# A change to a kernel

A Trainium2 kernel in raw Bass. Each change is traced through the code before it is run; then its result is given, and at the end why.

## The inputs

From the reference program:

~~~python
kernel_name = 'mk_seq_postln_d1_jaxref_r8_d2a42f'
~~~

The reference program's inputs, by name, type and shape:

~~~text
L0_attn_x: float32 [16, 256, 128]
L0_attn_Wq: float32 [128, 128]
L0_attn_Wk: float32 [32, 128]
L0_attn_Wv: float32 [32, 128]
L0_attn_Wg: float32 [32, 128]
L0_attn_Wo: float32 [128, 128]
L0_attn_q_gain: float32 [16]
L0_attn_lambda_param: float32 [16]
L0_ffn_cn_w1: float32 [128, 128]
L0_ffn_cn_b1: float32 [128]
L0_ffn_cn_w2: float32 [128, 64]
L0_ffn_cn_b2: float32 [64]
L0_ffn_cn_w3: float32 [64, 32]
L0_ffn_cn_b3: float32 [32]
L0_ffn_cn_w4: float32 [32, 1]
L0_ffn_cn_b4: float32 [1]
L0_ffn_gc_w1: float32 [128, 64]
L0_ffn_gc_b1: float32 [64]
L0_ffn_gc_w2: float32 [64, 32]
L0_ffn_gc_b2: float32 [32]
L0_ffn_gc_w3: float32 [32, 1]
L0_ffn_gc_b3: float32 [1]
L0_ffn_adaptive_range: float32 [1]
~~~

## The kernel

This version passes the check below. Parts that the changes do not touch are left out, as marked.

~~~python
import concourse.bass as bass
from concourse import mybir
from contextlib import ExitStack
F32 = mybir.dt.float32
BF16 = mybir.dt.bfloat16
I32 = mybir.dt.int32
ALU = mybir.AluOpType
ACT = mybir.ActivationFunctionType
AX = mybir.AxisListType
BATCH, SEQ, DIM = 16, 256, 128
HEADS, G, HD = 16, 4, 8
R = HEADS // G
HALF = HD // 2
T = SEQ // 128
# ... lines 15 to 18 left out
OUTROW = HALF + 1
PAD = 3 * OUTROW
# ... lines 21 to 23 left out
CYCLES = 3
TOK = BATCH * SEQ
# ... lines 26 to 37 left out
EARLY_PAD = OUTROW
EARLY_WIDTH = EARLY_PAD + 32
BLOCKS = len(KINDS) * R * 2
def reach(eng, sem, n):
    if not isinstance(n, int) or n > 0:
        eng.wait_ge(sem, n)
# ... lines 44 to 49 stand in the diff
        def sb(name, shape, dt=F32):
            return ctx.enter_context(nc.sbuf_tensor(name, shape, dt))
        def ps(name, shape, dt=F32):
            return ctx.enter_context(nc.psum_tensor(name, shape, dt))
        def sem(name):
            return ctx.enter_context(nc.semaphore(name))
        ident = sb("ident", [128, 128])
# ... lines 57 to 75 left out
        xT_in = [sb(f"xT_in{p}", [128, SEQ]) for p in range(2)]
# ... lines 77 to 120 left out
        X0 = sb("X0", [128, TOK])
        xsum = sb("xsum", [128, BATCH])
        X = sb("X", [128, TOK])
        Y = sb("Y", [128, TOK])
        cn_w1 = sb("cn_w1", [128, 128])
        cn_w2 = sb("cn_w2", [128, 64])
        cn_w3 = sb("cn_w3", [128, 64])
# ... lines 128 to 130 left out
        cn_b3 = sb("cn_b3", [128, 1])
# ... lines 132 to 144 left out
        local_gain = sb("local_gain", [128, 1])
        gain_diag = sb("gain_diag", [128, 128])
# ... lines 147 to 151 left out
        ratio = sb("ratio", [128, BATCH])
        h1 = sb("h1", [128, 4 * 512])
        h2 = sb("h2", [128, 2 * 512])
        h3 = sb("h3", [128, 512])
        coup = sb("coup", [128, 4, 512])
        cY = sb("cY", [128, 4, 512])
        f_stats = sb("f_stats", [128, 8, 4, 6])
        f_mom = sb("f_mom", [128, 8, 4, 2])
        f_var = sb("f_var", [128, 8, 4])
        f_rstd = sb("f_rstd", [128, 8, 4])
        f_shift = sb("f_shift", [128, 8, 4])
# ... lines 163 to 173 stand in the diff
                 "proj_done qkvg_ready gate_ready values_ready early_values_ready "
                 "square_done sum_sq_done sum_eps_done bits_step_done estimate_ready root_step_done rstd_ready turned_done rotated_done roped_done "
                 "part0_done rest1_done part1_done parts_ready gain_step_done bounded_ready ident16_ready early_ones_ready "
                 "block_part_done block_scored block_max_done max_step_done max_parts_ready "
                 "q0_turned_max q1_turned_max q0_ready_max q1_ready_max "
# ... lines 179 to 181 left out
                 "zeros_done powers_ready w_out_step_done gains_ready g1_done hg1_ready g2_done hg2_ready g3_done tanh_g_ready steady_done ratio_ready first_Y_loaded "
                 "h3_done gelu3_done "
                 "gain_diag_ready sums_ready turned_back f_stats_done f_moments_done f_var_done f_rstd_done f_shift_done result_ready last_ready").split()
        n_ = {n: sem(n) for n in names}
# ... lines 186 to 191 left out
        gelu1_done = [sem(f"gelu1_done{c}") for c in range(2)]
        h2_done = [sem(f"h2_done{c}") for c in range(2)]
        gelu2_done = [sem(f"gelu2_done{c}") for c in range(2)]
        z_done = [sem(f"z_done{j}") for j in range(4)]
        tanh_done = [sem(f"tanh_done{j}") for j in range(4)]
        cY_done = [sem(f"cY_done{j}") for j in range(4)]
        X_done = [sem(f"X_done{j}") for j in range(4)]
        Y_loaded = [[sem(f"Y_loaded{h}{j}") for j in range(4)] for h in range(2)]
        stored = [sem(f"stored{c}") for c in range(4)]
        block = ctx.enter_context(nc.Block())
# ... lines 202 to 209 left out
        def cycles(half_cycle):
            for u in range(2, 2 * CYCLES):
                half_cycle(u, u % 2)
        @block.sync
        def _(sp):
            sp.dma_start(gain[:, :], A["gain"]).then_inc(n_["gain_loaded"], 16)
            sp.dma_start(w_proj[:, :], A["w_proj"]).then_inc(n_["w_proj_loaded"], 16)
            sp.dma_start(xT_in[0][:, :], A["xT"][0]).then_inc(xT_loaded[0], 16)
            sp.dma_start(trig[:, :, :, :], A["trig"]).then_inc(n_["trig_loaded"], 16)
            sp.dma_start(ident[:, :], A["ident"]).then_inc(n_["ident_future_loaded"], 16)
            sp.dma_start(future_in[:, :, :], A["future"]).then_inc(n_["ident_future_loaded"], 16)
            sp.dma_start(xT_in[1][:, :], A["xT"][1]).then_inc(xT_loaded[1], 16)
            for tile, name in ((sel_s, "sel_s"), (lam, "lam"), (w_o0, "w_o0"), (w_o1, "w_o1")):
                sp.dma_start(tile[:, :], A[name]).then_inc(n_["w_out_loaded"], 16)
            for p in range(2):
                sp.dma_start(x_res[p][:, :, :], A["x"][p].rearrange("(t p) d -> p t d", p=128)).then_inc(res_loaded[p], 16)
            def load_projected(n, p):
                src = A["xT"][bass.ds(n + 2, 1)].rearrange("o d s -> d (o s)")
                sp.wait_ge(n_["proj_done"], n + 1)
                sp.dma_start(xT_in[p][:, :], src).then_inc(xT_loaded[p], 16)
            def load_residual(n, p):
# ... lines 231 to 239 stand in the diff
                sp.wait_ge(n_["X0_ready"], count * 2)
                reach(sp, n_["first_Y_loaded"], (count - 1) * 32)
                sp.dma_start(to_low, of_high).then_inc(n_["first_Y_loaded"], 16)
                sp.dma_start(to_high, of_low).then_inc(n_["first_Y_loaded"], 16)
            load_projected(0, 0)
# ... lines 245 to 250 left out
            with sp.Fori(2, BATCH // 2 - 1) as i:
                load_projected(sp.snap(i * 2), 0)
                load_residual(sp.snap(i * 2 - 2), 0)
                load_projected(sp.snap(i * 2 + 1), 1)
                load_residual(sp.snap(i * 2 - 1), 1)
                swap_first(sp.snap(i * 512 - 512), i)
            sp.wait_ge(n_["zeros_ready"], 2)
            loads = [(cn_w1[:, :], "cn_w1"), (cn_w2[:, :], "cn_w2"), (cn_w3[0:64, 0:32], "cn_w3"),
                     (cn_w3[64:128, 32:64], "cn_w3"), (cn_b1[:, :], "cn_b1"), (cn_b2[:, :], "cn_b2"),
                     (cn_b3[:, :], "cn_b3"), (cn_b4[:, 0:1], "cn_b4"), (gc_w1[:, :], "gc_w1"), (gc_w2[:, :], "gc_w2"),
# ... lines 261 to 263 left out
            for dst, name in loads:
                sp.dma_start(dst, A[name]).then_inc(n_["ffn_loaded"], 16)
            load_residual(BATCH - 4, 0)
            load_residual(BATCH - 3, 1)
            swap_first(512 * (BATCH // 2 - 2), BATCH // 2 - 1)
# ... lines 269 to 286 stand in the diff
                reach(pe, n_["qkvg_ready"], b)
                reach(pe, n_["summed_done"], b - 3)
                pe.wait_ge(xT_loaded[p], (half_b + 1) * 16)
                for t in range(T):
                    mm = pe.matmul(MA[:, t * PROJ:(t + 1) * PROJ], xT_in[p][:, t * 128:(t + 1) * 128], w_proj[:, :],
                                   start=True, stop=True)
                mm.then_inc(n_["proj_done"], 1)
            def turn_queries(b, t, parts_in="parts_ready", turned="turned"):
                pe.wait_ge(n_[parts_in], b + 1)
                if t == 1:
                    reach(pe, n_["heads_done"], b - 1)
                bank = (MC16, MB16)[t]
                for n in range(R * 2):
                    u = (t * R * 2 + n) * G
                    mm = pe.transpose(bank[:, n * 128:(n + 1) * 128],
# ... lines 302 to 311 left out
            def group_rows(g):
                return slice(32 * g, 32 * g + 32)
            def blocks_for_maximum(b, p):
# ... lines 315 to 317 left out
                for k, (kt, qt) in enumerate(KINDS):
                    for n in range(R * 2):
# ... lines 320 to 322 left out
                        bank = (MB, MC)[n % 2]
                        for g in range(G):
                            cols = bank[:, g * 128:(g + 1) * 128]
# ... lines 326 to 328 left out
                            mm = pe.matmul(cols, qT[p][group_rows(g), qt, r, s, :], kT[p][group_rows(g), kt, s, :],
                                           start=True, stop=k not in DIAGONAL)
                            if k in DIAGONAL:
                                mm = pe.matmul(cols, ident16[:, :], future16[:, qt, :], start=False, stop=True)
# ... lines 333 to 335 left out
            def halves(t):
                return slice(EDGE * t, EDGE * t + EDGE)
            def one_edge(rows, n):
                return ident16[rows, rows].rearrange("p (o n) -> p o n", o=1).broadcast_to([EDGE, n, EDGE])
            def past_scores(p, bank, s, h):
                for j in range(2):
                    rows = group_rows(2 * h + j)
                    q = qT[p][rows, 1, :, s, :].rearrange("p r (e n) -> p r e n", e=2)[:, :, ::-1, :]
                    mm = pe.matmul(bank[:, j, :], kT[p][rows, 0, s, :], q, start=True, stop=True)
                return mm
            def late_scores(p, bank, s, h):
                def part(t, keys, masked):
                    for j in range(2):
                        rows = group_rows(2 * h + j)
                        mm = pe.matmul(bank[halves(keys), j, t * 256:(t + 1) * 256], kT[p][rows, t, s, halves(keys)],
                                       qT[p][rows, t, :, s, halves(1 - t)], start=True, stop=not masked)
                    return mm
                for t in range(T):
                    part(t, 1 - t, True)
                for t in range(T):
                    for j in range(2):
                        rows = halves((j + h) % 2)
# ... lines 358 to 362 left out
            def early_scores(p, bank, h):
                for s in range(2):
                    for t in range(T):
                        for j in range(2):
                            rows = group_rows(2 * h + j)
                            pe.matmul(bank[halves(t), j, s * 256:(s + 1) * 256], kT[p][rows, t, s, halves(t)],
                                      qT[p][rows, t, :, s, halves(t)], start=s == 0, stop=False)
                for t in range(T):
                    for j in range(2):
                        rows = halves((j + h) % 2)
# ... lines 373 to 375 left out
            def scores(b, p, n, general):
# ... lines 377 to 385 left out
                bank = S[n % 2]
# ... lines 387 to 393 left out
            def weigh(b, p, m):
# ... lines 395 to 403 left out
                if m < 2:
                    at = PAD - OUTROW * (2 + s)
# ... lines 406 to 408 left out
                elif m < 4:
                    for t in range(T):
                        at = PAD - OUTROW * (2 * t + s)
# ... lines 412 to 415 left out
                else:
                    for s in range(2):
                        at = EARLY_PAD - OUTROW * s
# ... lines 419 to 443 left out
            def turn_x1(b, bank=MB):
                pe.wait_ge(n_["x1_ready"], b + 1)
                for t in range(T):
                    mm = pe.transpose(bank[:, t * 128:(t + 1) * 128], x1[:, t, :], ident[:, :])
                mm.then_inc(n_["x1_turned"], 1)
            def attend(b, p, half_b, general):
                first, second, last = (isinstance(b, int) and b == n for n in (0, 1, BATCH - 1))
# ... lines 451 to 453 left out
                if not first:
# ... lines 455 to 461 left out
                if not first and not second:
# ... lines 463 to 467 left out
                if not first:
# ... lines 469 to 474 left out
                if not first:
# ... lines 476 to 480 left out
                if not first:
# ... lines 482 to 503 left out
            def dense1(u, h, first, *blocks):
                for j in blocks:
# ... lines 506 to 508 left out
                    elif c == 0:
                        pe.wait_ge(gelu2_done[j], u)
                    else:
                        pe.wait_ge(gelu1_done[1], u)
                    if not first:
# ... lines 514 to 521 stand in the diff
            def dense2(u, c):
                pe.wait_ge(gelu1_done[c], u + 1)
                pe.wait_ge(gelu1_done[0], u + 1)
                bank = S[0][:, c, :]
                for j in range(2):
                    mm = pe.matmul(bank[64 * j:64 * j + 64, :], cn_w2[:, :], h1[:, (2 * c + j) * 512:(2 * c + j + 1) * 512],
                                   start=True, stop=True)
                mm.then_inc(h2_done[c], 1)
# ... lines 530 to 539 stand in the diff
                if u >= 1:
                    for j in range(1, 4):
                        pe.wait_ge(tanh_done[j], u)
                else:
                    pe.wait_ge(n_["summed_done"], BATCH)
# ... lines 545 to 547 left out
                for j in range(4):
                    rows = slice(32 * j, 32 * j + 32)
                    pe.matmul(Z_BANKS[j], cn_w4[rows, :], h3[rows, :], start=True, stop=True).then_inc(z_done[j], 1)
            def global_net(h, layer):
                bank = O
                if layer == 1:
                    if h == 1:
                        pe.wait_ge(tanh_done[2], 1)
                    pe.wait_ge(n_["xsum_ready"], 8 * (h + 1))
                    pe.matmul(bank[0:64, 0:8], gc_w1[:, :], xsum[:, 8 * h:8 * h + 8], start=True, stop=True).then_inc(n_["g1_done"], 1)
                elif layer == 2:
                    pe.wait_ge(n_["hg1_ready"], h + 1)
                    pe.matmul(bank[0:32, 0:8], gc_w2[:, :], hg1[:, :], start=True, stop=True).then_inc(n_["g2_done"], 1)
                else:
                    pe.wait_ge(n_["hg2_ready"], h + 1)
                    pe.matmul(bank[:, 0:8], gc_w3[:, :], hg2[:, :], start=True, stop=True).then_inc(n_["g3_done"], 1)
            def half_cycle(u, h):
                dense1(u, h, False, 0)
                dense3(u - 1)
                dense1(u, h, False, 1)
                spread_z(u - 1)
# ... lines 569 to 594 stand in the diff
            dense1(0, 0, True, 0, 1)
            turn_outputs(last_b)
            turn_x1(last_b - 1, MC)
            dense1(0, 0, True, 2, 3)
            turn_heads(last_b, False)
# ... lines 600 to 605 left out
            turn_x1(last_b, S[1][:, 0, :])
# ... lines 607 to 609 left out
            spread_z(0)
            dense1(1, 1, True, 2, 3)
            global_net(1, 1)
            dense2(1, 0)
            global_net(1, 2)
# ... lines 615 to 625 stand in the diff
            def copy_projection(b, p):
                act.wait_ge(n_["proj_done"], b + 1)
                reach(act, n_["values_ready"], b - 1)
                act.activation(qkvg[p][:, :, :].rearrange("p t c -> p (t c)"), MA[:, 0:T * PROJ], ACT.Copy)\
                   .then_inc(n_["qkvg_ready"], 1)
            def keep_x1(b, bank=MB):
                at = b * SEQ
                act.wait_ge(n_["x1_turned"], b + 1)
                act.activation(X0[:, bass.ds(at, SEQ)], bank[:, 0:SEQ], ACT.Copy).then_inc(n_["X0_ready"], 1)
# ... lines 635 to 638 left out
            def exponentials(b, n):
                kind, s, h = TILES[n]
                act.wait_ge(scores_done[n], b + 1)
                if n % 2 == 0:
                    reach(act, pv_done[n // 2], b)
                pair = slice(2 * h, 2 * h + 2)
                dst = (probs_early[:, pair, :] if kind == EARLY
                       else (probs_past if kind == PAST else probs_late)[:, s, pair, :])
                act.activation(dst, S[n % 2][:, :, :], ACT.Exp).then_inc(exp_done[n], 1)
            def copy_outputs(b):
                for done in pv_done:
                    act.wait_ge(done, b + 1)
                reach(act, n_["o_turned"], b)
                act.activation(o_sb[:, :], O[:, :], ACT.Copy).then_inc(n_["o_ready"], 1)
            def copy_heads(b):
                act.wait_ge(n_["heads_turned"], b + 1)
                reach(act, n_["projected"], b)
                act.activation(headsT[:, :], MA[:, 0:T * 128], ACT.Copy).then_inc(n_["headsT_ready"], 1)
            def attend(b, p, half_b):
                first, second, last = (isinstance(b, int) and b == n for n in (0, 1, BATCH - 1))
# ... lines 659 to 661 left out
                if not first:
# ... lines 663 to 670 left out
                if not first and not second:
# ... lines 672 to 675 left out
                if not first:
# ... lines 677 to 683 left out
            act.activation(ident16[:, :], ident[:, :], ACT.Copy).then_inc(n_["ident16_ready"], 1)
# ... lines 685 to 697 left out
            def global_net(h, layer):
                bank = O
                act.wait_ge(n_[f"g{layer}_done"], h + 1)
                if layer == 1:
                    act.activation(hg1[:, :], bank[0:64, 0:8], ACT.Gelu, bias=gc_b1[:, :], scale=1.0 / SEQ).then_inc(n_["hg1_ready"], 1)
                elif layer == 2:
                    act.activation(hg2[:, :], bank[0:32, 0:8], ACT.Gelu, bias=gc_b2[:, :]).then_inc(n_["hg2_ready"], 1)
                else:
                    act.activation(tanh_g[:, 8 * h:8 * h + 8], bank[:, 0:8], ACT.Tanh, bias=gc_b3[:, 1:2], scale=0.5)\
                       .then_inc(n_["tanh_g_ready"], 1)
            def gelu1(u, c):
# ... lines 709 to 711 left out
                act.activation(h1[:, c * 1024:(c + 1) * 1024], S[c][:, :, :].rearrange("p s n -> p (s n)"),
                               ACT.Gelu, bias=cn_b1[:, :]).then_inc(gelu1_done[c], 1)
            def coupling_tanh(u, *blocks):
                for j in blocks:
                    act.wait_ge(z_done[j], u + 1)
                    if u >= 1:
                        act.wait_ge(cY_done[j], u)
                    act.activation(coup[:, j, :], Z_BANKS[j], ACT.Tanh, bias=cn_b4[:, 1:2], scale=0.5).then_inc(tanh_done[j], 1)
            def gelu2(u, c):
                act.wait_ge(h2_done[c], u + 1)
                if u >= 1:
                    act.wait_ge(n_["h3_done"], u)
                act.activation(h2[:, c * 512:(c + 1) * 512], S[0][:, c, :], ACT.Gelu, bias=cn_b2[:, :])\
                   .then_inc(gelu2_done[c], 1)
            def gelu3(u):
                act.wait_ge(n_["h3_done"], u + 1)
# ... lines 728 to 734 stand in the diff
                coupling_tanh(u - 1, 0, 1, 2)
                gelu1(u, 1)
# ... lines 737 to 749 stand in the diff
            gelu1(0, 0)
            keep_x1(BATCH - 2, MC)
            gelu1(0, 1)
            copy_heads(BATCH - 1)
            gelu2(0, 0)
# ... lines 755 to 757 left out
            keep_x1(BATCH - 1, S[1][:, 0, :])
# ... lines 759 to 766 left out
            coupling_tanh(0, 3)
            gelu2(1, 1)
            global_net(1, 3)
            cycles(half_cycle)
            gelu3(5)
# ... lines 772 to 777 stand in the diff
            dve.memset(one_half[:, :], 1.5)
            for t in range(T):
                for rows in range(T):
                    dve.memset(own_half[EDGE * rows:EDGE * rows + EDGE, t, :, :], 1.0 if rows == t else 0.0)
            dve.memset(minus_half[:, :], -0.5).then_inc(n_["powers_ready"], 1)
            dve.wait_ge(n_["gain_loaded"], 16)
            dve.tensor_tensor(gain_sq[:, :], gain[:, :], gain[:, :], ALU.mult).then_inc(n_["gain_step_done"], 1)
            dve.wait_ge(n_["gain_step_done"], 1)
            dve.tensor_reduce(gain_top[:, :], gain_sq[:, :], AX.X, ALU.max).then_inc(n_["gain_step_done"], 1)
# ... lines 787 to 790 left out
            for t in range(T):
                for s in range(2):
                    for table, c, sign in ((rope_cos, 0, 1.0), (rope_sin, 1, 1.0 - 2.0 * s)):
                        row = trig[:, c, t, :].rearrange("p (o d) -> p o d", o=1)
                        dve.scalar_tensor_tensor(
                            out=table[:, t, 0:HEADS, s, :], in0=row.broadcast_to([128, HEADS, HALF]), scalar=SCALE * sign,
                            in1=gain[:, :].rearrange("p (h o) -> p h o", o=1).broadcast_to([128, HEADS, HALF]),
                            op0=ALU.mult, op1=ALU.mult)
                        last = dve.tensor_scalar(table[:, t, HEADS:, s, :], row.broadcast_to([128, G, HALF]), ROOT * sign, None, ALU.mult)
            last.then_inc(n_["tables_ready"], 1)
            def rotate(b, p):
                x_heads = qkvg[p][:, :, 0:QK].rearrange("p t (n d) -> p t n d", d=HALF)
                dve.wait_ge(n_["qkvg_ready"], b + 1)
                dve.tensor_tensor(square[:, :, :], qkvg[p][:, :, 0:QK], qkvg[p][:, :, 0:QK], ALU.mult).then_inc(n_["square_done"], 1)
                flat = lambda a: a.rearrange("p t h s d -> p t (h s d)")
                dve.tensor_tensor(flat(turned[:, :, :, :, :]), qkvg[p][:, :, 0:QK], flat(rope_cos[:, :, :, :, :]), ALU.mult)
                dve.wait_ge(n_["square_done"], b + 1)
                dve.tensor_reduce(sum_sq[:, :], square[:, :, :].rearrange("p t (h c) -> p (t h) c", c=HD), AX.X, ALU.add)\
                   .then_inc(n_["sum_sq_done"], 1)
                for t in range(T):
                    last = dve.tensor_tensor(turned2[:, t, :, :, :], qkvg[p][:, t, 0:QK].rearrange("p (h s d) -> p h s d", s=2, d=HALF)[:, :, ::-1, :],
                                             rope_sin[:, t, :, :, :], ALU.mult)
                last.then_inc(n_["turned_done"], 1)
                dve.wait_ge(n_["sum_sq_done"], b + 1)
                dve.tensor_scalar(sum_eps[:, :], sum_sq[:, :], HD * RMS_EPS, None, ALU.add).then_inc(n_["sum_eps_done"], 1)
                dve.wait_ge(n_["sum_eps_done"], b + 1)
                dve.tensor_scalar(bits[:, :].bitcast(I32), sum_eps[:, :].bitcast(I32), -0.5, ROOT_BITS, ALU.mult, ALU.add)\
                   .then_inc(n_["bits_step_done"], 1)
                dve.wait_ge(n_["turned_done"], b + 1)
                dve.tensor_tensor(rotated[:, :, :], flat(turned[:, :, :, :, :]), flat(turned2[:, :, :, :, :]), ALU.add)\
                   .then_inc(n_["rotated_done"], 1)
                dve.wait_ge(n_["bits_step_done"], b * 3 + 1)
                dve.tensor_tensor(bits_sq[:, :], bits[:, :], bits[:, :], ALU.mult).then_inc(n_["bits_step_done"], 1)
                dve.wait_ge(n_["bits_step_done"], b * 3 + 2)
                dve.scalar_tensor_tensor(out=bits_step[:, :], in0=bits_sq[:, :], scalar=-0.5, in1=sum_eps[:, :],
                                         op0=ALU.mult, op1=ALU.mult).then_inc(n_["bits_step_done"], 1)
                dve.wait_ge(n_["bits_step_done"], b * 3 + 3)
                dve.scalar_tensor_tensor(out=estimate[0][:, :], in0=bits_step[:, :], scalar=1.5, in1=bits[:, :],
                                         op0=ALU.add, op1=ALU.mult).then_inc(n_["estimate_ready"], 1)
            def normalize_queries(b):
                dve.wait_ge(n_["rotated_done"], b + 1)
                dve.wait_ge(n_["rstd_ready"], b + 1)
                for t in range(T):
                    for lo, hi, at, n in ((0, HEADS, t * R * 2 * G, R * 2), (HEADS, HEADS + G, NQ + t * 2 * G, 2)):
                        last = dve.tensor_tensor(
                            roped[:, at:at + n * G, :].rearrange("p (n g) d -> p g n d", g=G),
                            rotated[:, t, lo * HD:hi * HD].rearrange("p (g n d) -> p g n d", g=G, d=HALF),
                            rstd[:, t, lo:hi, :].rearrange("p h s -> p (h s)").rearrange("p (g n o) -> p g n o", g=G, o=1)
                            .broadcast_to([128, G, n, HALF]), ALU.mult)
                last.then_inc(n_["roped_done"], 1)
            def split(b):
                def slots(lo, n, a, b_, src):
                    dst = parts[:, a:b_, lo:lo + n, :]
                    src = src[:, a:b_, :].rearrange("p u (o d) -> p u o d", o=1)
                    return dst, (src.broadcast_to([128, b_ - a, n, HALF]) if n > 1 else src)
                N = NQ + NK
                dve.wait_ge(n_["roped_done"], b + 1)
                reach(dve, n_["k_turned"], b)
# ... lines 849 to 852 left out
                dve.tensor_tensor(rest1[:, :, :], roped[:, :, :], parts[:, :, 0, :], ALU.subtract).then_inc(n_["rest1_done"], 1)
# ... lines 854 to 876 left out
            def subtract_maximum(b, p):
                for k in range(len(KINDS)):
                    for n in range(R * 2):
                        dve.wait_ge(n_["block_scored"], b * BLOCKS + k * R * 2 + n + 1)
                        dve.tensor_reduce(block_max[:, k, n * G:(n + 1) * G], (MB, MC)[n % 2][:, :].rearrange("p (g n) -> p g n", g=G),
                                          AX.X, ALU.max).then_inc(n_["block_max_done"], 1)
# ... lines 883 to 886 left out
                dve.tensor_scalar(minus_max[:, :], row_max[:, :], -1.0, None, ALU.mult).then_inc(n_["max_step_done"], 1)
# ... lines 888 to 891 left out
                dve.tensor_tensor(row_max[:, :], minus_max[:, :], slot(0), ALU.subtract).then_inc(n_["max_step_done"], 1)
# ... lines 893 to 895 left out
                dve.tensor_tensor(minus_max[:, :], row_max[:, :], slot(1), ALU.subtract).then_inc(n_["max_step_done"], 1)
# ... lines 897 to 901 left out
            def normalize_heads(b):
# ... lines 903 to 907 left out
                for t in range(T):
                    last = dve.tensor_tensor(
# ... lines 910 to 914 left out
            def add_residual(b, p, half_b):
                dve.wait_ge(n_["projected"], b + 1)
                dve.wait_ge(res_loaded[p], (half_b + 1) * 16)
                dve.tensor_tensor(summed[:, :, :].rearrange("p t d -> p (t d)"), MA[:, 0:T * 128],
                                  x_res[p][:, :, :].rearrange("p t d -> p (t d)"), ALU.add).then_inc(n_["summed_done"], 1)
# ... lines 920 to 934 left out
            def sum_x1(b):
                at = b * SEQ
                reach_alone(dve, n_["X0_ready"], b + 1, n_["zeros_ready"])
                dve.tensor_reduce(xsum[:, bass.ds(b, 1)], X0[:, bass.ds(at, SEQ)], AX.X, ALU.add).then_inc(n_["xsum_ready"], 1)
            def attend(b, p, half_b, general):
                first, second, last = (isinstance(b, int) and b == n for n in (0, 1, BATCH - 1))
# ... lines 941 to 953 left out
                if general:
                    if not first:
# ... lines 956 to 960 left out
                if not first and not general:
# ... lines 962 to 964 left out
                if not first and not second:
# ... lines 966 to 968 left out
            def output_weights():
                dve.wait_ge(n_["w_out_loaded"], 64)
                dve.tensor_scalar(mix[:, 0:1], lam[:, :], sel_s[:, 1:2], sel_s[:, 0:1], ALU.mult, ALU.add)
                dve.tensor_scalar(mix[:, 1:2], lam[:, :], sel_s[:, 2:3], sel_s[:, 0:1], ALU.mult, ALU.add).then_inc(n_["w_out_step_done"], 1)
                dve.wait_ge(n_["w_out_step_done"], 1)
                dve.tensor_scalar(w_out[:, :], w_o1[:, :], mix[:, 0:1], None, ALU.mult).then_inc(n_["w_out_step_done"], 1)
                dve.wait_ge(n_["w_out_step_done"], 2)
                dve.scalar_tensor_tensor(out=w_out[:, :], in0=w_o0[:, :], scalar=mix[:, 1:2], in1=w_out[:, :],
                                         op0=ALU.mult, op1=ALU.add).then_inc(n_["w_out_step_done"], 1)
            def attention(general):
# ... lines 979 to 986 left out
                for p in range(2):
                    for t in range(T):
                        at = EARLY_PAD + 2 * OUTROW * t + HALF
                        last = dve.memset(early_values[p][EDGE * t:EDGE * t + EDGE, :, :, at:at + 1], 2.0)
# ... lines 991 to 1000 left out
            def coupling_gains():
                dve.wait_ge(n_["ffn_loaded"], 16 * FFN_LOADS)
                dve.tensor_scalar(global_gain[:, :], arange_in[:, :], 0.7, None, ALU.mult)
                dve.tensor_scalar(gain_raw[:, :], arange_in[:, :], 0.3, None, ALU.mult).then_inc(n_["gains_ready"], 1)
                dve.wait_ge(n_["gains_ready"], 1)
                dve.tensor_scalar(gain_tiny[:, :], gain_raw[:, :], gain_raw[:, :], TINY * TINY, ALU.mult, ALU.is_lt).then_inc(n_["gains_ready"], 1)
                dve.wait_ge(n_["gains_ready"], 2)
                dve.scalar_tensor_tensor(out=gain_kept[:, :], in0=gain_tiny[:, :], scalar=2 * TINY, in1=gain_raw[:, :],
                                         op0=ALU.mult, op1=ALU.add).then_inc(n_["gains_ready"], 1)
                dve.wait_ge(n_["gains_ready"], 3)
                dve.tensor_tensor(local_gain[:, :], gain_kept[:, :], turn_sign[:, :], ALU.mult)
                dve.reciprocal(gain_inverse[:, :], gain_kept[:, :]).then_inc(n_["gains_ready"], 1)
                dve.wait_ge(n_["gains_ready"], 4)
                dve.tensor_scalar(gain_diag[:, :], ident[:, :], local_gain[:, :], None, ALU.mult).then_inc(n_["gain_diag_ready"], 1)
            def steady_ratio(h):
                at = slice(8 * h, 8 * h + 8)
                dve.wait_ge(n_["gains_ready"], 4)
                dve.wait_ge(n_["tanh_g_ready"], h + 1)
                dve.tensor_scalar(steady[:, at], tanh_g[:, at], global_gain[:, :], 0.1, ALU.mult, ALU.add).then_inc(n_["steady_done"], 1)
# ... lines 1020 to 1063 stand in the diff
                dve.scalar_tensor_tensor(out=f_shift[:, f, :], in0=f_mom[:, f, :, 0], scalar=-1.0, in1=f_rstd[:, f, :],
                                         op0=ALU.mult, op1=ALU.mult).then_inc(n_["f_shift_done"], 1)
            last_b = BATCH - 1
            coupling_gains()
            normalize(last_b - 1)
            normalize_heads(last_b)
            sum_x1(last_b - 1)
            add_residual(last_b, 1, BATCH // 2 - 1)
            normalize(last_b)
            sum_x1(last_b)
            steady_ratio(0)
# ... lines 1075 to 1095 stand in the diff
                pool.memset(values[p][:, :, :, :, :], 0.0)
                pool.memset(early_values[p][:, :, :, :], 0.0)
            pool.memset(parts[:, :, :, :], 0.0).then_inc(n_["zeros_done"], 1)
            pool.wait_ge(n_["zeros_done"], 1)
# ... lines 1100 to 1102 left out
            pool.memset(cn_w3[:, :], 0.0).then_inc(n_["zeros_ready"], 1)
            def root(count, mean, eps, shifted, sem_in, sem_mid, out_, sem_out):
                n = shifted.shape[-1]
                pool.wait_ge(sem_in, count)
                pool.tensor_tensor(shifted, mean, eps[:, 0:n], ALU.add).then_inc(sem_mid, 1)
                pool.wait_ge(sem_mid, count)
                pool.tensor_tensor(out_, shifted, minus_half[:, 0:n], ALU.pow).then_inc(sem_out, 1)
            def refine(count):
                steps = 4 * NEWTON
                before = steps * (count - 1)
                done = n_["root_step_done"]
                pool.wait_ge(n_["estimate_ready"], count)
                pool.tensor_tensor(minus_half_sum[:, :], sum_eps[:, :], minus_half[:, :], ALU.mult).then_inc(done, 1)
                for n in range(NEWTON):
                    if n > 0:
                        pool.wait_ge(done, before + 4 * n + 1)
                    y = estimate[n][:, :]
                    pool.tensor_tensor(root_sq[:, :], y, y, ALU.mult).then_inc(done, 1)
                    pool.wait_ge(done, before + 4 * n + 2)
                    pool.tensor_tensor(root_step[:, :], root_sq[:, :], minus_half_sum[:, :], ALU.mult).then_inc(done, 1)
                    pool.wait_ge(done, before + 4 * n + 3)
                    pool.tensor_tensor(root_sq[:, :], root_step[:, :], one_half[:, :], ALU.add).then_inc(done, 1)
                    pool.wait_ge(done, before + 4 * n + 4)
                    if n < NEWTON - 1:
                        pool.tensor_tensor(estimate[n + 1][:, :], y, root_sq[:, :], ALU.mult).then_inc(done, 1)
                    else:
                        both = lambda a: a.rearrange("p (h o) -> p h o", o=1).broadcast_to([128, T * (HEADS + G), 2])
                        pool.tensor_tensor(rstd[:, :, :, :].rearrange("p t h s -> p (t h) s"), both(y), both(root_sq[:, :]),
                                           ALU.mult).then_inc(n_["rstd_ready"], 1)
            def early_copy(b, p):
                pool.wait_ge(n_["values_ready"], b + 1)
                reach(pool, pv_done[4], b - 1)
                for t in range(T):
                    at = EARLY_PAD + 2 * OUTROW * t
                    last = pool.tensor_tensor(early_values[p][:, :, :, at:at + HALF].rearrange("p g s d -> p (g s) d"),
                                              values[p][:, t, :, :, PAD:PAD + HALF].rearrange("p g s d -> p (g s) d"),
                                              own_half[:, t, :, :], ALU.mult)
                last.then_inc(n_["early_values_ready"], 1)
            def attend(b, p, half_b):
                first, last = (isinstance(b, int) and b == n for n in (0, BATCH - 1))
# ... lines 1143 to 1147 left out
                if not first:
                    root(b, moments[:, :, 1], ln_eps, var_eps[:, :], n_["moments_done"], n_["var_eps_done"],
                         ln_rstd[:, :], n_["ln_rstd_ready"])
            pool.wait_ge(n_["powers_ready"], 1)
            refine(1)
            early_copy(0, 0)
            refine(2)
            batches(pool, attend)
# ... lines 1156 to 1165 stand in the diff
                pool.wait_ge(n_["f_var_done"], f + 1)
                pool.tensor_tensor(f_rstd[:, f, :], f_var[:, f, :], minus_half[:, 0:4], ALU.pow).then_inc(n_["f_rstd_done"], 1)
FFN_LOADS = 17
ORDER = list(range(128)) + list(range(192, 256)) + list(range(128, 192))
def constants():
    import math
    import numpy as np
    pos = np.arange(SEQ, dtype=np.float32)
# ... lines 1174 to 1182 left out
    return dict(ident=np.eye(128, dtype=np.float32), trig=np.ascontiguousarray(trig), sel_s=sel_s, turn_sign=turn_sign,
                future=np.ascontiguousarray(np.triu(np.full((SEQ, SEQ), FUTURE, np.float32), 1)[ORDER][:, ORDER]
                                            .reshape(T, 128, T, 128)[range(T), :, range(T)].transpose(1, 0, 2)))
def kernel(**inputs):
# ... lines 1187 to 1189 left out
    I = {k.replace("L0_attn_", "").replace("L0_ffn_", ""): np.asarray(v) for k, v in inputs.items()}
# ... lines 1191 to 1194 left out
    def both(half):
        return np.broadcast_to(woT[:, :, half:half + 1], (R, G, 2, HALF, DIM)).reshape(128, DIM)
    col = lambda a, n: np.tile(a.reshape(-1, 1), (n, 1))
    arrays = dict(
# ... lines 1199 to 1202 left out
        cn_w1=I["cn_w1"], cn_w2=I["cn_w2"], cn_w3=I["cn_w3"], cn_w4=np.broadcast_to(np.tile(I["cn_w4"].reshape(32, 1), (4, 1)), (128, 128)),
        cn_b1=col(I["cn_b1"], 1), cn_b2=col(I["cn_b2"], 2), cn_b3=col(I["cn_b3"], 4), cn_b4=col(I["cn_b4"], 128),
# ... lines 1205 to 1211 left out
    out = nc.dram_tensor("out", (TOK, DIM), F32, kind="ExternalOutput").ap()
    block_kernel(nc, aps, out)
    r = run_bass_kernel_spmd(nc, [{f"in_{k}": v for k, v in arrays.items()}], core_ids=[0])
    return r.results[0]["out"].reshape(BATCH, SEQ, DIM)
~~~

## The check

Each version is built for the chip and then run in the instruction-level simulator with its race detector on. The run must end, and the outputs must be finite and agree with the reference within bounds. A version can fail by a data race, a semaphore race, a deadlock, NaN or inf, wrong values, a read of memory that it has not written, or a refusal by the build. The simulator fills memory that was never written with NaN and refuses most reads of bytes that still belong to an earlier tile.

## Change 1, to the kernel above

~~~diff
--- before.py
+++ after.py
@@ -44,6 +44,20 @@
 def reach_alone(eng, sem, n, zeros_ready):
     eng.wait_ge(zeros_ready, 1)
     reach(eng, sem, n)
+def block_batches(j, spread):
+    c, m = divmod(j, 2)
+    return [4 * c + (2 * n + m if spread else 2 * m + n) for n in range(2)]
+def block_of(tile, h, j, spread):
+    c, m = divmod(j, 2)
+    at = h * TOK // 2 + c * 4 * SEQ
+    half = tile[:, at:at + 4 * SEQ]
+    if spread:
+        return half.rearrange("p (a m n) -> p m a n", a=2, m=2)[:, m, :, :]
+    return half.rearrange("p (m a n) -> p m a n", a=2, m=2)[:, m, :, :]
+def enters_spread(u):
+    return u // 2 % 2 == 1
+def leaves_spread(u):
+    return not enters_spread(u)
 def block_kernel(nc, A, out):
     ctx = ExitStack()
     with ctx:
@@ -163,11 +177,14 @@
         result = sb("result", [128, 4, 4, DIM])
         S = [ps(f"S{i}", [128, 2, R * 128]) for i in range(2)]
         O = ps("O", [128, R * 128])
-        MA = ps("MA", [128, 512])
-        MB = ps("MB", [128, 512])
+        MBA = ps("MBA", [128, 2, 512])
+        MB, MA = MBA[:, 0, :], MBA[:, 1, :]
         MC = ps("MC", [128, 512])
         Z_BANKS = (MB[:, :], MA[:, :], O[:, :], MC[:, :])
-        BACK_BANKS = (S[0][:, 0, :], S[0][:, 1, :], S[1][:, 0, :], S[1][:, 1, :], MB[:, :], MA[:, :], O[:, :], MC[:, :])
+        BACK_BANKS = (S[1][:, 0, :], S[1][:, 1, :], S[0][:, 0, :], S[0][:, 1, :], MB[:, :], MA[:, :], O[:, :], MC[:, :])
+        def back_chunk(f, t):
+            bank = BACK_BANKS[0 if f == 7 and t >= 2 else f]
+            return bank[:, t * 128:(t + 1) * 128]
         MB16 = MB[:, :].bitcast(BF16)
         MC16 = MC[:, :].bitcast(BF16)
         names = ("w_proj_loaded gain_loaded trig_loaded ident_future_loaded w_out_loaded ffn_loaded tables_ready zeros_ready biases_halved "
@@ -231,9 +248,12 @@
                 res = A["x"][bass.ds(n + 2, 1)].rearrange("o (t p) d -> p (o t) d", p=128)
                 sp.wait_ge(n_["summed_done"], n + 1)
                 sp.dma_start(x_res[p][:, :, :], res).then_inc(res_loaded[p], 16)
-            def swap_halves(src, at, done):
-                sp.dma_start(Y[0:64, at], src[64:128, at]).then_inc(done, 16)
-                sp.dma_start(Y[64:128, at], src[0:64, at]).then_inc(done, 16)
+            def swap_halves(u, j):
+                h = u % 2
+                to, of = block_of(Y, h, j, leaves_spread(u)), block_of(X, h, j, leaves_spread(u))
+                sp.wait_ge(X_done[j], u + 1)
+                sp.dma_start(to[0:64], of[64:128]).then_inc(Y_loaded[h][j], 16)
+                sp.dma_start(to[64:128], of[0:64]).then_inc(Y_loaded[h][j], 16)
             def swap_first(start, count):
                 at = bass.ds(start, 512)
                 to_low, to_high, of_low, of_high = Y[0:64, at], Y[64:128, at], X0[0:64, at], X0[64:128, at]
@@ -269,18 +289,17 @@
             swap_first(512 * (BATCH // 2 - 1), BATCH // 2)
             for u in range(4):
                 for j in range(4):
-                    at = 2048 * (u % 2) + 512 * j
-                    sp.wait_ge(X_done[j], u + 1)
-                    swap_halves(X, slice(at, at + 512), Y_loaded[u % 2][j])
+                    swap_halves(u, j)
             for f in range(8):
-                if f < 7:
-                    sp.wait_ge(n_["result_ready"], f + 1)
-                else:
+                sp.wait_ge(n_["result_ready"], f + 1)
+                if f == 7:
                     sp.wait_ge(n_["last_ready"], 1)
-                sp.dma_start(out.rearrange("(f t p) d -> f p t d", t=4, p=128)[f], result[:, f % 4, :, :])\
-                  .then_inc(stored[f % 4], 16)
+                h, j = divmod(f, 4)
+                for n, b in enumerate(block_batches(j, True)):
+                    rows = out[(8 * h + b) * SEQ:(8 * h + b + 1) * SEQ, :].rearrange("(t p) d -> p t d", p=128)
+                    sp.dma_start(rows, result[:, j, 2 * n:2 * n + 2, :]).then_inc(stored[j], 16)
             for c in range(4):
-                sp.wait_ge(stored[c], 32)
+                sp.wait_ge(stored[c], 64)
         @block.tensor
         def _(pe):
             def project(b, p, half_b):
@@ -514,8 +533,7 @@
                         pe.wait_ge(X_done[j], u - 1)
                     elif u == 1:
                         pe.wait_ge(n_["X0_ready"], (10, 12, BATCH, BATCH)[j])
-                    at = h * 2048 + j * 512
-                    mm = pe.matmul(S[c][:, j % 2, :], cn_w1[:, :], X[:, at:at + 512] if not first else X0[:, at:at + 512],
+                    mm = pe.matmul(S[c][:, j % 2, :], cn_w1[:, :], block_of(X0 if first else X, h, j, enters_spread(u)),
                                    start=True, stop=True)
                     if j % 2 == 1:
                         mm.then_inc(h1_done[c], 1)
@@ -530,10 +548,15 @@
             def dense3(u):
                 for c in range(2):
                     pe.wait_ge(gelu2_done[c], u + 1)
-                reach(pe, tanh_done[0], u)
+                for j in range(2):
+                    reach(pe, tanh_done[j], u)
                 for c in range(2):
-                    mm = pe.matmul(MB[64 * c:64 * c + 64, :], cn_w3[:, :], h2[:, c * 512:(c + 1) * 512],
-                                   start=True, stop=True)
+                    for half in range(2):
+                        for j in range(2):
+                            rows, to = slice(64 * j, 64 * j + 64), 32 * (2 * c + half)
+                            at = c * 512 + half * 256
+                            mm = pe.matmul(MBA[to:to + 32, j, 0:256], cn_w3[rows, 32 * j:32 * j + 32], h2[rows, at:at + 256],
+                                           start=True, stop=True)
                 mm.then_inc(n_["h3_done"], 1)
             def spread_z(u):
                 pe.wait_ge(n_["gelu3_done"], u + 1)
@@ -569,26 +592,26 @@
                 dense1(u, h, False, 2, 3)
                 dense2(u, 0)
                 dense2(u, 1)
-            def turn_back(f, tiles=range(4)):
-                if f < 4:
-                    pe.wait_ge(X_done[f], 2 * CYCLES - 1)
-                    pe.wait_ge((gelu2_done[0], gelu2_done[1], gelu1_done[1], gelu1_done[1])[f], 2 * CYCLES)
+            def turn_back(f):
+                h, j = divmod(f, 4)
+                chunk = lambda tile, t: block_of(tile, h, j, True)[:, t // 2, t % 2 * 128:t % 2 * 128 + 128]
+                if h == 0:
+                    pe.wait_ge(X_done[j], 2 * CYCLES - 1)
+                    pe.wait_ge((gelu1_done[1], gelu1_done[1], gelu2_done[0], gelu2_done[1])[j], 2 * CYCLES)
+                    for t in range(4):
+                        mm = pe.transpose(back_chunk(f, t), chunk(X, t), ident[:, :])
                 else:
-                    pe.wait_ge(n_["sums_ready"], f - 3)
                     pe.wait_ge(n_["gain_diag_ready"], 1)
-                    pe.wait_ge(cY_done[f - 4], 2 * CYCLES)
-                    pe.wait_ge(tanh_done[f - 4], 2 * CYCLES)
-                bank = BACK_BANKS[f]
-                for t in tiles:
-                    at = f * 512 + t * 128
-                    cols = bank[:, t * 128:(t + 1) * 128]
-                    pe.matmul(cols, X0[:, at:at + 128], ident[:, :], start=True, stop=False)
-                    if f < 4:
-                        mm = pe.matmul(cols, X[:, at:at + 128], ident[:, :], start=False, stop=True)
-                    else:
-                        mm = pe.matmul(cols, cY[:, f - 4, t * 128:(t + 1) * 128], gain_diag[:, :], start=False, stop=True)
-                if t == 3:
-                    mm.then_inc(n_["turned_back"], 1)
+                    pe.wait_ge(tanh_done[j], 2 * CYCLES)
+                    pe.wait_ge(cY_done[j], 2 * CYCLES)
+                    if f == 7:
+                        pe.wait_ge(n_["result_ready"], 1)
+                    for t in range(4):
+                        cols = back_chunk(f, t)
+                        pe.matmul(cols, chunk(X0, t), ident[:, :], start=True, stop=False)
+                        pe.matmul(cols, chunk(X, t), ident[:, :], start=False, stop=False)
+                        mm = pe.matmul(cols, cY[:, j, t * 128:(t + 1) * 128], gain_diag[:, :], start=False, stop=True)
+                mm.then_inc(n_["turned_back"], 1)
             last_b = BATCH - 1
             weigh(last_b, last_b % 2, 4)
             pe.wait_ge(n_["ffn_loaded"], 16 * FFN_LOADS)
@@ -615,11 +638,11 @@
             dense2(1, 1)
             global_net(1, 3)
             cycles(half_cycle)
-            turn_back(0, range(2))
+            turn_back(0)
             dense3(5)
-            turn_back(0, range(2, 4))
+            turn_back(1)
             spread_z(5)
-            for f in range(1, 8):
+            for f in range(2, 8):
                 turn_back(f)
         @block.scalar
         def _(act):
@@ -728,7 +751,8 @@
                 if u >= 1:
                     for done in z_done:
                         act.wait_ge(done, u)
-                act.activation(h3[:, :], MB[:, :], ACT.Gelu, bias=cn_b3[:, :]).then_inc(n_["gelu3_done"], 1)
+                act.activation(h3[:, :].rearrange("p (j n) -> p j n", j=2), MBA[:, :, 0:256], ACT.Gelu, bias=cn_b3[:, :])\
+                   .then_inc(n_["gelu3_done"], 1)
             def half_cycle(u, h):
                 gelu3(u - 1)
                 gelu1(u, 0)
@@ -737,13 +761,12 @@
                 gelu2(u, 0)
                 coupling_tanh(u - 1, 3)
                 gelu2(u, 1)
-            def store_normalized(f):
+            def store_normalized(f, chunks=range(4)):
                 act.wait_ge(n_["f_shift_done"], f + 1)
                 if f >= 4:
-                    act.wait_ge(stored[f % 4], 16)
-                bank = BACK_BANKS[f]
-                for t in range(4):
-                    a = act.activation(result[:, f % 4, t, :], bank[:, t * 128:(t + 1) * 128], ACT.Identity,
+                    act.wait_ge(stored[f % 4], 32)
+                for t in chunks:
+                    a = act.activation(result[:, f % 4, t, :], back_chunk(f, t), ACT.Identity,
                                        bias=f_shift[:, f, t:t + 1], scale=f_rstd[:, f, t:t + 1])
                 a.then_inc(n_["result_ready"], 1)
             copy_outputs(BATCH - 1)
@@ -772,6 +795,7 @@
             coupling_tanh(5, 0, 1, 2, 3)
             for f in range(7):
                 store_normalized(f)
+            store_normalized(7, range(2, 4))
         @block.vector
         def _(dve):
             dve.memset(ln_eps[:, :], LN_EPS)
@@ -1020,44 +1044,47 @@
                 dve.wait_ge(n_["steady_done"], h + 1)
                 dve.tensor_scalar(ratio[:, at], steady[:, at], gain_inverse[:, :], None, ALU.mult).then_inc(n_["ratio_ready"], 1)
             def add_turned(u, h, j):
-                at = h * 2048 + j * 512
-                old = X0 if u < 2 else X
+                block = lambda tile: block_of(tile, h, j, leaves_spread(u))
+                old = X0 if u < 2 or u == 2 * CYCLES - 2 else X
                 dve.wait_ge(n_["ratio_ready"], h + 1)
                 dve.wait_ge(tanh_done[j], u + 1)
                 if u < 2:
-                    dve.wait_ge(n_["first_Y_loaded"], 32 * (4 * h + j + 1))
+                    dve.wait_ge(n_["first_Y_loaded"], 32 * (4 * h + j // 2 * 2 + 2))
                 else:
-                    dve.wait_ge(Y_loaded[h][j], 32 * (u // 2))
-                for n in range(2):
-                    b = 8 * h + 2 * j + n
+                    for i in range(2):
+                        dve.wait_ge(Y_loaded[h][j // 2 * 2 + i], 32 * (u // 2))
+                for n, b in enumerate(block_batches(j, leaves_spread(u))):
                     part = slice(n * SEQ, (n + 1) * SEQ)
-                    last = dve.scalar_tensor_tensor(out=cY[:, j, part], in0=coup[:, j, part], scalar=ratio[:, b:b + 1],
-                                                    in1=Y[:, at + n * SEQ:at + (n + 1) * SEQ], op0=ALU.add, op1=ALU.mult)
+                    last = dve.scalar_tensor_tensor(out=cY[:, j, part], in0=coup[:, j, part], scalar=ratio[:, 8 * h + b:8 * h + b + 1],
+                                                    in1=block(Y)[:, n, :], op0=ALU.add, op1=ALU.mult)
                 last.then_inc(cY_done[j], 1)
                 if u == 2 * CYCLES - 1:
                     return
                 dve.wait_ge(cY_done[j], u + 1)
-                dve.scalar_tensor_tensor(out=X[:, at:at + 512], in0=cY[:, j, :], scalar=local_gain[:, :], in1=old[:, at:at + 512],
-                                         op0=ALU.mult, op1=ALU.add).then_inc(X_done[j], 1)
+                if u == 2 * CYCLES - 2:
+                    dve.wait_ge(n_["sums_ready"], j // 2 * 2 + 2)
+                dve.scalar_tensor_tensor(out=block(X), in0=cY[:, j, :].rearrange("p (a n) -> p a n", a=2), scalar=local_gain[:, :],
+                                         in1=block(old), op0=ALU.mult, op1=ALU.add).then_inc(X_done[j], 1)
+            def add_states(j):
+                block = lambda tile: block_of(tile, 0, j, leaves_spread(2 * CYCLES - 4))
+                dve.wait_ge(X_done[j], 2 * CYCLES - 3)
+                dve.tensor_tensor(block(X0), block(X0), block(X), ALU.add).then_inc(n_["sums_ready"], 1)
             def half_cycle(u, h):
                 for j in range(4):
                     add_turned(u, h, j)
             def stats_of(f):
                 dve.wait_ge(n_["turned_back"], f + 1)
-                bank = BACK_BANKS[f]
                 for t in range(4):
-                    last = dve.bn_stats(f_stats[:, f, t, :], bank[:, t * 128:(t + 1) * 128])
+                    last = dve.bn_stats(f_stats[:, f, t, :], back_chunk(f, t))
                 last.then_inc(n_["f_stats_done"], 1)
                 dve.wait_ge(n_["f_stats_done"], f + 1)
                 for t in range(4):
                     last = dve.bn_aggr(f_mom[:, f, t, :], f_stats[:, f, t, :])
                 last.then_inc(n_["f_moments_done"], 1)
-            def store_normalized(f):
-                dve.wait_ge(n_["f_rstd_done"], f + 1)
-                dve.wait_ge(stored[f % 4], 16)
-                for t in range(4):
-                    last = dve.tensor_scalar(result[:, f % 4, t, :], BACK_BANKS[f][:, t * 128:(t + 1) * 128], f_mom[:, f, t, 0:1],
-                                             f_rstd[:, f, t:t + 1], ALU.subtract, ALU.mult)
+            def store_last():
+                for t in range(2):
+                    last = dve.tensor_scalar(result[:, 3, t, :], back_chunk(7, t), f_mom[:, 7, t, 0:1],
+                                             f_rstd[:, 7, t:t + 1], ALU.subtract, ALU.mult)
                 last.then_inc(n_["last_ready"], 1)
             def shift_of(f):
                 dve.wait_ge(n_["f_rstd_done"], f + 1)
@@ -1075,21 +1102,35 @@
             half_cycle(0, 0)
             steady_ratio(1)
             half_cycle(1, 1)
-            for u in range(2, 2 * CYCLES - 1):
+            for u in range(2, 2 * CYCLES - 2):
                 half_cycle(u, u % 2)
+            add_states(0)
+            add_states(1)
+            add_turned(4, 0, 0)
+            add_states(2)
+            add_turned(4, 0, 1)
+            add_states(3)
+            add_turned(4, 0, 2)
+            add_turned(4, 0, 3)
             stats_of(0)
+            stats_of(1)
             add_turned(5, 1, 0)
             shift_of(0)
+            stats_of(2)
             add_turned(5, 1, 1)
-            stats_of(1)
+            shift_of(1)
+            stats_of(3)
+            shift_of(2)
             add_turned(5, 1, 2)
-            shift_of(1)
+            stats_of(4)
+            shift_of(3)
             add_turned(5, 1, 3)
-            stats_of(2)
-            for f in range(3, 8):
+            for f in range(5, 8):
                 stats_of(f)
                 shift_of(f - 1)
-            store_normalized(7)
+            dve.wait_ge(stored[3], 32)
+            shift_of(7)
+            store_last()
         @block.gpsimd
         def _(pool):
             for p in range(2):
@@ -1156,10 +1197,6 @@
             last_b = BATCH - 1
             root(last_b + 1, moments[:, :, 1], ln_eps, var_eps[:, :], n_["moments_done"], n_["var_eps_done"],
                  ln_rstd[:, :], n_["ln_rstd_ready"])
-            for j in range(4):
-                at = slice(2048 + 512 * j, 2560 + 512 * j)
-                pool.wait_ge(X_done[j], 2 * CYCLES - 2)
-                pool.tensor_tensor(X0[:, at], X0[:, at], X[:, at], ALU.add).then_inc(n_["sums_ready"], 1)
             for f in range(8):
                 pool.wait_ge(n_["f_moments_done"], f + 1)
                 pool.tensor_tensor(f_var[:, f, :], f_mom[:, f, :, 1], ln_eps[:, :], ALU.add).then_inc(n_["f_var_done"], 1)
~~~

### Trace

1. Hunks in order.
 - Helpers `block_batches`, `block_of`, `enters_spread`, `leaves_spread`: column regrouping of X, X0, Y.
 - PSUM: MA and MB become `MBA` [128, 2, 512]; `BACK_BANKS` is reordered; `back_chunk` puts chunks t>=2 of f=7 in S[1][:, 0].
 - SP: `swap_halves(u, j)` uses views; each f stores with two DMAs; `stored` targets are 32 and 64.
 - PE: `dense1` operand; `dense3` writes both banks of MBA from two row groups; `turn_back` is rewritten and moved.
 - ACT: `gelu3` reads both banks; `store_normalized(7, range(2, 4))` is added.
 - DVE: `add_turned` views and waits, `add_states`, `store_last`, new tail order.
 - Pool: the sums loop is removed.

2. Space and shapes. S takes four banks, O one, MBA two, MC one: eight. MBA holds 4096 bytes per partition, so j=0 and j=1 are one bank each. `MB[:, :]` and its bitcast act on a contiguous 2 KiB slice. SBUF tiles do not grow.

3. Does the regrouping keep data with its batch? `dense2` leaves block 2c+j in h2 rows 64j, columns c*512. `dense3` sends half `half` of it to partitions 32*(2c+half), bank j. `gelu3` places it at h3 columns j*256. `spread_z` for row group (c, m) thus yields [half m of block 2c, half m of block 2c+1]. With plain input that is batches 4c+m and 4c+2+m, equal to `block_batches(j, True)`. With spread input, half m of block 2c+n is batch 4c+2m+n, the plain list. Input is plain at u=0,1, spread at 2,3, plain at 4,5; output is the opposite. `block_of` offsets a*512+m*256 and m*512+a*256 agree. For h=1, `8 * h + b` picks the ratio column.

4. `dense3` operands: K=64 at row 0 or 64, M=32 at output 0, 32, 64 or 96, weights from the diagonal blocks loaded into `cn_w3`. The warning about row tiles sharing a bank applies: the Trainium skill's PSUM page says two TensorE writes from different row tiles into one bank collide. Here row tile j writes only bank j, and the column tiles inside a bank are separate. All 128 partitions by 2 by 256 are written before `gelu3` reads. `start=True` clears one bank and quadrant, which holds no open group.

5. Who still uses MA when `dense3` writes it? For u>=1 the readers are the tanhs of blocks 0 and 1, and both are now awaited at u. `gelu3` reads are followed by `spread_z` through `gelu3_done`. For u=0 there is no wait in `dense3`, while `add_residual(15)` reads MA. The call `dense3(0)` is in lines left out (600 to 605 or 607 to 609). If it follows `turn_x1(last_b, S[1][:, 0, :])`, the wait `x1_ready` >= 16 orders the residual read first. The half-cycle order (block 0, `dense3`, block 1, `spread_z`) fits 607 to 609, but those lines are unseen. This stays a residual risk.

6. Deadlock from the added tanh wait? PE in half cycle 2 runs `dense3(1)` and needs `tanh_done[1]` >= 1, from ACT's tanh of u=0. At u=5 it needs 5, from `coupling_tanh(4, 0, 1, 2)` in ACT's half cycle 5, fed by `spread_z(4)`, issued earlier. No cycle.

7. X and Y now overlap across block names. At u=2, h=0, j=0 DVE writes plain X block 0, covering parts of spread blocks 0 and 1. Readers: `dense1(2)` finished all blocks before `dense3(2)`, hence before `tanh_done[0]` = 3; swaps (0,0) and (0,1) are covered by `Y_loaded[h][j // 2 * 2 + i]` >= 32. The same two waits also order DVE's own earlier X writes, since each swap waited `X_done`. At u<2, the first-Y counts are 64, 64, 128, 128 for h=0, and 256 for the last of h=1: all four batches of the group. `dense1(4)` reads plain block j, written by u=2 under the same name, so `X_done[j]` >= 3 suffices.

8. Y overwrite by swap (u, j): its only readers are the two `cY` instructions of the same block and layout. The X instruction waits `cY_done[j]` before it raises `X_done[j]`. Earlier Y DMAs of the pair were awaited by DVE. `Y_loaded` reaches 32, is consumed, then 64; no mixing.

9. `add_states`. X_done[j] >= 3 means u=2 is complete. X0 += X in plain layout, then u=4 writes spread X from X0. `add_turned(4, 0, 0)` waits `sums_ready` 2 and the sums of 0 and 1 precede it; block 1 also needs 2; blocks 2 and 3 need 4, and `add_states(3)` stands before block 2. X ends as X0 + X2 + gain*cY, exactly what the h=0 transpose needs. For h=1, X0 is untouched, and X0 + X + diag(gain)*cY is summed on PE.

10. `turn_back` banks. f=0,1 use S[1] after `gelu1_done[1]` = 6; f=2,3 use S[0] halves after `gelu2_done` = 6. f=4 to 7 wait `tanh_done[j]` 6, the last reader of each Z bank. X for h=1 spans two plain blocks from u=3: `cY_done[j]` 6 follows DVE's wait for both `Y_loaded[1]` at 64, which follow `X_done` 4. The f=7 chunks in S[1][:, 0] wait `result_ready` >= 1; ACT's f=0 read had itself followed DVE's statistics. Each group opens and closes before the next `start=True` in its bank.

11. Tail order by hand. PE: back 0, `dense3(5)`, back 1, `spread_z(5)`, back 2 to 7. DVE: statistics 0 and 1 need back 0 and 1, both before `spread_z(5)`; `add_turned(5,1,0)` then needs tanh 6. Statistics 4 needs back 4, which needs `cY_done[0]` 6, already given. Statistics 7 needs cY 3 and result 1; ACT's store 0 needs shift 0, issued long before. Shifts are issued 0 to 7 in order, matching Pool's order of roots.

12. Storing. `result_ready` totals 8. Each f adds 32 to `stored[j]`, so 32 frees the slot and 64 ends it. DVE's wait `stored[3]` >= 32 depends on ACT's store 3 and shift 3, both earlier. For f=7 DVE writes chunks 0, 1 from MC and ACT writes chunks 2, 3 from S[1]: disjoint results, separate banks. `f_rstd` 8 is awaited in `shift_of(7)` before `store_last`, and the Pool chain orders `f_mom`. Row addresses use `block_batches(j, True)`, two 128-row chunks per batch, matching t // 2 and t % 2.

13. Weighing: no printed line fails. The riskiest new access is the write of bank MA by `dense3`; for u>=1 the loop of `reach(pe, tanh_done[j], u)` closes it, and for u=0 the unseen placement decides, with the `x1_ready` wait in `turn_x1` as the likely closing line. Forecast: a pass, with a data race at that first call as the main alternative.

Verdict before the run: it passes the check (chance of passing: 82 in 100).

### Result

The version passed the check. It also gave the right result on a Trainium2 chip.

## Why change 1 passed

A near version failed with a data race:

~~~text
PsumBankConflict: PSUM bank conflict (core 0): Activation READ(MC) and the earlier DVE READ(MC) both use PSUM bank 7, partitions 0-31, and nothing orders them: the earlier instruction is DVE instruction #812 and engine Activation is only synchronized with DVE instructions through #810.
[cut]
~~~

From that version to this one (the hunks that bear on the fault; one other is left out):

~~~diff
--- before.py
+++ after.py
@@ -183,4 +183,7 @@
         Z_BANKS = (MB[:, :], MA[:, :], O[:, :], MC[:, :])
         BACK_BANKS = (S[1][:, 0, :], S[1][:, 1, :], S[0][:, 0, :], S[0][:, 1, :], MB[:, :], MA[:, :], O[:, :], MC[:, :])
+        def back_chunk(f, t):
+            bank = BACK_BANKS[0 if f == 7 and t >= 2 else f]
+            return bank[:, t * 128:(t + 1) * 128]
         MB16 = MB[:, :].bitcast(BF16)
         MC16 = MC[:, :].bitcast(BF16)
@@ -598,11 +600,13 @@
                     pe.wait_ge((gelu1_done[1], gelu1_done[1], gelu2_done[0], gelu2_done[1])[j], 2 * CYCLES)
                     for t in range(4):
-                        mm = pe.transpose(bank[:, t * 128:(t + 1) * 128], chunk(X, t), ident[:, :])
+                        mm = pe.transpose(back_chunk(f, t), chunk(X, t), ident[:, :])
                 else:
                     pe.wait_ge(n_["gain_diag_ready"], 1)
                     pe.wait_ge(tanh_done[j], 2 * CYCLES)
                     pe.wait_ge(cY_done[j], 2 * CYCLES)
+                    if f == 7:
+                        pe.wait_ge(n_["result_ready"], 1)
                     for t in range(4):
-                        cols = bank[:, t * 128:(t + 1) * 128]
+                        cols = back_chunk(f, t)
                         pe.matmul(cols, chunk(X0, t), ident[:, :], start=True, stop=False)
                         pe.matmul(cols, chunk(X, t), ident[:, :], start=False, stop=False)
@@ -762,7 +766,6 @@
                 if f >= 4:
                     act.wait_ge(stored[f % 4], 32)
-                bank = BACK_BANKS[f]
                 for t in chunks:
-                    a = act.activation(result[:, f % 4, t, :], bank[:, t * 128:(t + 1) * 128], ACT.Identity,
+                    a = act.activation(result[:, f % 4, t, :], back_chunk(f, t), ACT.Identity,
                                        bias=f_shift[:, f, t:t + 1], scale=f_rstd[:, f, t:t + 1])
                 a.then_inc(n_["result_ready"], 1)
@@ -1072,7 +1075,6 @@
             def stats_of(f):
                 dve.wait_ge(n_["turned_back"], f + 1)
-                bank = BACK_BANKS[f]
                 for t in range(4):
-                    last = dve.bn_stats(f_stats[:, f, t, :], bank[:, t * 128:(t + 1) * 128])
+                    last = dve.bn_stats(f_stats[:, f, t, :], back_chunk(f, t))
                 last.then_inc(n_["f_stats_done"], 1)
                 dve.wait_ge(n_["f_stats_done"], f + 1)
@@ -1082,5 +1084,5 @@
             def store_last():
                 for t in range(2):
-                    last = dve.tensor_scalar(result[:, 3, t, :], BACK_BANKS[7][:, t * 128:(t + 1) * 128], f_mom[:, 7, t, 0:1],
+                    last = dve.tensor_scalar(result[:, 3, t, :], back_chunk(7, t), f_mom[:, 7, t, 0:1],
                                              f_rstd[:, 7, t:t + 1], ALU.subtract, ALU.mult)
                 last.then_inc(n_["last_ready"], 1)
~~~

The sharpest risk is the final group f=7, where DVE's `store_last` and ACT's `store_normalized(7, range(2, 4))` run side by side. ACT's last wait on a DVE semaphore is `f_shift_done` of 8 (its other wait there, `stored[3]` of 32, concerns the f=3 stores), and `shift_of(7)` comes before `store_last`, so nothing orders their reads. In the near version both sides took f=7 from `BACK_BANKS[7]`, which is MC. The message reports exactly an Activation READ(MC) against DVE #812 READ(MC), with Activation synchronized only through #810. These are likely a `store_last` read and ACT's read of chunk 2 or 3; the message does not name the source lines.

The rule comes from the message and the PSUM skill page: two engines may not use one bank and quadrant unordered, and reads against reads count, even at disjoint columns.

`bank = BACK_BANKS[0 if f == 7 and t >= 2 else f]` moves chunks 2 and 3 to `S[1][:, 0, :]`, so DVE reads MC while ACT reads another bank. That bank still held f=0, so PE waits `pe.wait_ge(n_["result_ready"], 1)`. ACT's f=0 read follows `f_shift_done` of 1, hence DVE's statistics. The reads in `stats_of(7)` precede `shift_of(7)`, which ACT awaits.

The trace in hindsight. The forecast was right. Step 12 decided it: "DVE writes chunks 0, 1 from MC and ACT writes chunks 2, 3 from S[1]", with separate banks. Step 10 closed the reuse of that bank through `result_ready` >= 1. Step 5 rested on left-out lines for the place of `dense3(0)`, and step 13 ranked that as the riskiest access. The simulator run settles that doubt for the checker, and the chip run gave the right result. Step 13 could have ranked the parallel f=7 reads higher, since the near version failed there.

To carry over. When the last tile's readout is split between ScalarE and VectorE, check that their unordered reads lie in different PSUM banks, and that the borrowed bank's earlier readers are awaited before TensorE rewrites it.
